# Bounding the number of outstanding row scatters on the GpSimd queue in the expert dispatch

A Trainium2 kernel in raw Bass, reviewed for correctness before it was run.

## The reference

~~~python
import numpy as np
import jax
import jax.numpy as jnp
def _softmax(x, axis=-1):
    return jax.nn.softmax(x, axis=axis)
def _gelu(x):
    return jax.nn.gelu(x, approximate=True)
def _silu(x):
    return jax.nn.silu(x)
def _sigmoid(x):
    return jax.nn.sigmoid(x)
def _layernorm(x, axis=-1, eps=1e-05):
    m = jnp.mean(x, axis=axis, keepdims=True)
    v = jnp.var(x, axis=axis, keepdims=True)
    return (x - m) / jnp.sqrt(v + eps)
def _scatter_add(tgt, idx, src, axis=0):
    return tgt.at[idx].add(src)
def _segment_sum(src, seg, n):
    return jax.ops.segment_sum(src, seg, n)
kernel_name = 'mk_decoder_preln_d1_seqx_r4_f0cea7'
def setup_inputs(seed: int=0):
    np.random.seed(seed)
    _w = jnp.asarray
    def _rec_inputs():
        import jax
        import jax.numpy as jnp
        _rk = jax.random.key(seed)
        x = -0.000125 + 0.9999 * jax.random.normal(jax.random.fold_in(_rk, 1), (4, 1024, 256), jnp.float32)
        _lenS = 1024 - jax.random.randint(jax.random.fold_in(_rk, 7), (4,), 0, max(1, 1024 // 4) + 1, jnp.int32)
        _lenS2 = 77 - jax.random.randint(jax.random.fold_in(_rk, 8), (4,), 0, max(1, 77 // 4) + 1, jnp.int32)
        _ctx_768P = jax.random.normal(jax.random.fold_in(_rk, 11), (4, 16, 192), jnp.float32)
        _ctx_768c = jax.random.dirichlet(jax.random.fold_in(_rk, 511), 0.3 * jnp.ones((16,), jnp.float32), (4, 77))
        _ctx_768t = jnp.einsum('bsk,bkd->bsd', _ctx_768c, _ctx_768P)
        _ctx_768t = _ctx_768t * jax.lax.rsqrt(jnp.mean(jnp.square(_ctx_768t)) + 1e-12) * 0.953939
        ctx_768 = 0.00272024 + 0.999456 * (_ctx_768t + 0.3 * jax.random.normal(jax.random.fold_in(_rk, 611), (4, 77, 192), jnp.float32))
        return (x, ctx_768)
    x, ctx_768 = _rec_inputs()
    def _L0_attn_setup():
        import jax, jax.numpy as jnp
        import numpy as np
        B, T, D_MODEL = (2, 128, 256)
        D_INNER, D_HEAD, D_CONV = (512, 64, 4)
        N_HEADS, D_STATE = (32, 32)
        DT_MIN, DT_MAX, K_MAX, EPS = (0.0001, 0.1, 0.5, 1e-08)
        def _forward(x, W_in, dw_weight, dw_bias, W_bc, W_out, skip, A_log, dt_bias):
            Bsz, Tlen, D = x.shape
            DI, K = dw_weight.shape
            H, N = A_log.shape
            DH = DI // H
            proj = jnp.einsum('btd,od->bto', x, W_in)
            gate = proj[..., :DI]
            value_raw = proj[..., DI:2 * DI]
            params = proj[..., 2 * DI:].reshape(Bsz, Tlen, H, 2)
            xp = jnp.pad(value_raw, ((0, 0), (K - 1, 0), (0, 0)))
            conv = dw_bias + sum((xp[:, k:k + Tlen, :] * dw_weight[:, k] for k in range(K)))
            value = jax.nn.silu(conv)
            dt = jnp.clip(jax.nn.softplus(params[..., 0] + dt_bias), DT_MIN, DT_MAX)
            kd = K_MAX * jax.nn.sigmoid(params[..., 1])
            A = jnp.exp(A_log)
            bc = jnp.einsum('bti,oi->bto', value, W_bc).reshape(Bsz, Tlen, H, 4, N)
            bc = bc / (jnp.sqrt(jnp.sum(bc * bc, axis=-1, keepdims=True)) + EPS)
            Bz, Bx, Cz, Cx = (bc[..., 0, :], bc[..., 1, :], bc[..., 2, :], bc[..., 3, :])
            u = value.reshape(Bsz, Tlen, H, DH)
            def step(carry, inp):
                z, s = carry
                u_t, dt_t, k_t, Bz_t, Bx_t, Cz_t, Cx_t = inp
                dtE = dt_t[:, :, None, None]
                S = 1.0 / (1.0 + dt_t[..., None] * k_t[..., None] + (dt_t * dt_t)[..., None] * A)
                z = S[..., None] * (z - dtE * A[None, :, :, None] * s + dtE * (Bz_t[..., None] * u_t[:, :, None, :]))
                s = s + dtE * z + dtE * (Bx_t[..., None] * u_t[:, :, None, :])
                y = jnp.einsum('bhn,bhnd->bhd', Cz_t, z) + jnp.einsum('bhn,bhnd->bhd', Cx_t, s)
                return ((z, s), y)
            tm = lambda a: jnp.moveaxis(a, 1, 0)
            init = (jnp.zeros((Bsz, H, N, DH), x.dtype), jnp.zeros((Bsz, H, N, DH), x.dtype))
            _, ys = jax.lax.scan(step, init, (tm(u), tm(dt), tm(kd), tm(Bz), tm(Bx), tm(Cz), tm(Cx)))
            y = jnp.moveaxis(ys, 0, 1).reshape(Bsz, Tlen, DI)
            y = (y + skip * value) * jax.nn.silu(gate)
            return jnp.einsum('bti,oi->bto', y, W_out)
        key = jax.random.key(seed)
        ks = jax.random.split(key, 8)
        n = lambda k, sh, s=1.0: jax.random.normal(k, sh, jnp.float32) * s
        return {'x': n(ks[0], (B, T, D_MODEL)), 'W_in': n(ks[1], (2 * D_INNER + N_HEADS * 2, D_MODEL), D_MODEL ** (-0.5)), 'dw_weight': n(ks[2], (D_INNER, D_CONV), D_CONV ** (-0.5)), 'dw_bias': n(ks[3], (D_INNER,), 0.1), 'W_bc': n(ks[4], (N_HEADS * 4 * D_STATE, D_INNER), D_INNER ** (-0.5)), 'W_out': n(ks[5], (D_MODEL, D_INNER), D_INNER ** (-0.5)), 'skip': jnp.ones((D_INNER,), jnp.float32), 'A_log': n(ks[6], (N_HEADS, D_STATE), 0.5), 'dt_bias': n(ks[7], (N_HEADS,), 0.5)}
    _L0_attn_all = _L0_attn_setup()
    _L0_attn_in = {k: v for k, v in _L0_attn_all.items() if k in ('W_in', 'dw_weight', 'dw_bias', 'W_bc', 'W_out', 'skip', 'A_log', 'dt_bias')}
    del _L0_attn_all
    def _L0_xattn_setup():
        import jax, jax.numpy as jnp
        import numpy as np
        N_HEADS = 16
        DIM_EMBED = 256
        DIM_CROSS = 192
        DIM_HEAD = DIM_EMBED // N_HEADS
        key = jax.random.key(seed)
        ks = jax.random.split(key, 10)
        B, Sq, Sk = (8, 1024, 77)
        s_e = 1.0 / np.sqrt(DIM_EMBED)
        s_c = 1.0 / np.sqrt(DIM_CROSS)
        return {'x': jax.random.normal(ks[0], (B, Sq, DIM_EMBED), jnp.float32), 'y': jax.random.normal(ks[1], (B, Sk, DIM_CROSS), jnp.float32), 'wq': jax.random.normal(ks[2], (DIM_EMBED, DIM_EMBED), jnp.float32) * s_e, 'bq': jax.random.normal(ks[3], (DIM_EMBED,), jnp.float32) * 0.01, 'wk': jax.random.normal(ks[4], (DIM_CROSS, DIM_EMBED), jnp.float32) * s_c, 'bk': jax.random.normal(ks[5], (DIM_EMBED,), jnp.float32) * 0.01, 'wv': jax.random.normal(ks[6], (DIM_CROSS, DIM_EMBED), jnp.float32) * s_c, 'bv': jax.random.normal(ks[7], (DIM_EMBED,), jnp.float32) * 0.01, 'wo': jax.random.normal(ks[8], (DIM_EMBED, DIM_EMBED), jnp.float32) * s_e, 'bo': jax.random.normal(ks[9], (DIM_EMBED,), jnp.float32) * 0.01}
    _L0_xattn_all = _L0_xattn_setup()
    _L0_xattn_in = {k: v for k, v in _L0_xattn_all.items() if k in ('wq', 'bq', 'wk', 'bk', 'wv', 'bv', 'wo', 'bo')}
    del _L0_xattn_all
    def _L0_ffn_setup():
        import jax, jax.numpy as jnp
        import numpy as np
        D_MODEL = 256
        D_FF = 1024
        NUM_M = 2
        E_ROUTER = 8 * NUM_M - 1
        D_FF_R = D_FF // NUM_M
        TOP_K = NUM_M * 2 - 1
        B, T = (2, 512)
        def _expert_stack(x, W1, b1, W2, b2):
            h = jax.nn.gelu(jnp.einsum('btd,edf->ebtf', x, W1) + b1[:, None, None, :], approximate=False)
            return jnp.einsum('ebtf,efd->ebtd', h, W2) + b2[:, None, None, :]
        key = jax.random.key(seed)
        ks = jax.random.split(key, 12)
        s = lambda fan_in: 1.0 / np.sqrt(fan_in)
        x = jax.random.normal(ks[0], (B, T, D_MODEL), dtype=jnp.float32)
        sW1 = jax.random.uniform(ks[1], (1, D_MODEL, D_FF), jnp.float32, -s(D_MODEL), s(D_MODEL))
        sb1 = jax.random.uniform(ks[2], (1, D_FF), jnp.float32, -s(D_MODEL), s(D_MODEL))
        sW2 = jax.random.uniform(ks[3], (1, D_FF, D_MODEL), jnp.float32, -s(D_FF), s(D_FF))
        sb2 = jax.random.uniform(ks[4], (1, D_MODEL), jnp.float32, -s(D_FF), s(D_FF))
        rW1 = jax.random.uniform(ks[5], (E_ROUTER, D_MODEL, D_FF_R), jnp.float32, -s(D_MODEL), s(D_MODEL))
        rb1 = jax.random.uniform(ks[6], (E_ROUTER, D_FF_R), jnp.float32, -s(D_MODEL), s(D_MODEL))
        rW2 = jax.random.uniform(ks[7], (E_ROUTER, D_FF_R, D_MODEL), jnp.float32, -s(D_FF_R), s(D_FF_R))
        rb2 = jax.random.uniform(ks[8], (E_ROUTER, D_MODEL), jnp.float32, -s(D_FF_R), s(D_FF_R))
        gW = jax.random.uniform(ks[9], (D_MODEL, E_ROUTER), jnp.float32, -s(D_MODEL), s(D_MODEL))
        gb = jax.random.uniform(ks[10], (E_ROUTER,), jnp.float32, -s(D_MODEL), s(D_MODEL))
        return {'x': x, 'sW1': sW1, 'sb1': sb1, 'sW2': sW2, 'sb2': sb2, 'rW1': rW1, 'rb1': rb1, 'rW2': rW2, 'rb2': rb2, 'gW': gW, 'gb': gb}
    _L0_ffn_all = _L0_ffn_setup()
    _L0_ffn_in = {k: v for k, v in _L0_ffn_all.items() if k in ('sW1', 'sb1', 'sW2', 'sb2', 'rW1', 'rb1', 'rW2', 'rb2', 'gW', 'gb')}
    del _L0_ffn_all
    return {'x': x, 'ctx_768': ctx_768, 'L0_attn_W_in': _L0_attn_in['W_in'], 'L0_attn_dw_weight': _L0_attn_in['dw_weight'], 'L0_attn_dw_bias': _L0_attn_in['dw_bias'], 'L0_attn_W_bc': _L0_attn_in['W_bc'], 'L0_attn_W_out': _L0_attn_in['W_out'], 'L0_attn_skip': _L0_attn_in['skip'], 'L0_attn_A_log': _L0_attn_in['A_log'], 'L0_attn_dt_bias': _L0_attn_in['dt_bias'], 'L0_xattn_wq': _L0_xattn_in['wq'], 'L0_xattn_bq': _L0_xattn_in['bq'], 'L0_xattn_wk': _L0_xattn_in['wk'], 'L0_xattn_bk': _L0_xattn_in['bk'], 'L0_xattn_wv': _L0_xattn_in['wv'], 'L0_xattn_bv': _L0_xattn_in['bv'], 'L0_xattn_wo': _L0_xattn_in['wo'], 'L0_xattn_bo': _L0_xattn_in['bo'], 'L0_ffn_sW1': _L0_ffn_in['sW1'], 'L0_ffn_sb1': _L0_ffn_in['sb1'], 'L0_ffn_sW2': _L0_ffn_in['sW2'], 'L0_ffn_sb2': _L0_ffn_in['sb2'], 'L0_ffn_rW1': _L0_ffn_in['rW1'], 'L0_ffn_rb1': _L0_ffn_in['rb1'], 'L0_ffn_rW2': _L0_ffn_in['rW2'], 'L0_ffn_rb2': _L0_ffn_in['rb2'], 'L0_ffn_gW': _L0_ffn_in['gW'], 'L0_ffn_gb': _L0_ffn_in['gb']}
def reference(x, ctx_768, L0_attn_W_in, L0_attn_dw_weight, L0_attn_dw_bias, L0_attn_W_bc, L0_attn_W_out, L0_attn_skip, L0_attn_A_log, L0_attn_dt_bias, L0_xattn_wq, L0_xattn_bq, L0_xattn_wk, L0_xattn_bk, L0_xattn_wv, L0_xattn_bv, L0_xattn_wo, L0_xattn_bo, L0_ffn_sW1, L0_ffn_sb1, L0_ffn_sW2, L0_ffn_sb2, L0_ffn_rW1, L0_ffn_rb1, L0_ffn_rW2, L0_ffn_rb2, L0_ffn_gW, L0_ffn_gb):
    import jax
    import jax.numpy as jnp
    def _L0_attn_ref(x, W_in, dw_weight, dw_bias, W_bc, W_out, skip, A_log, dt_bias):
        import jax, jax.numpy as jnp
        import numpy as np
        B, T, D_MODEL = (2, 128, 256)
        D_INNER, D_HEAD, D_CONV = (512, 64, 4)
        N_HEADS, D_STATE = (32, 32)
        DT_MIN, DT_MAX, K_MAX, EPS = (0.0001, 0.1, 0.5, 1e-08)
        def _forward(x, W_in, dw_weight, dw_bias, W_bc, W_out, skip, A_log, dt_bias):
            Bsz, Tlen, D = x.shape
            DI, K = dw_weight.shape
            H, N = A_log.shape
            DH = DI // H
            proj = jnp.einsum('btd,od->bto', x, W_in)
            gate = proj[..., :DI]
            value_raw = proj[..., DI:2 * DI]
            params = proj[..., 2 * DI:].reshape(Bsz, Tlen, H, 2)
            xp = jnp.pad(value_raw, ((0, 0), (K - 1, 0), (0, 0)))
            conv = dw_bias + sum((xp[:, k:k + Tlen, :] * dw_weight[:, k] for k in range(K)))
            value = jax.nn.silu(conv)
            dt = jnp.clip(jax.nn.softplus(params[..., 0] + dt_bias), DT_MIN, DT_MAX)
            kd = K_MAX * jax.nn.sigmoid(params[..., 1])
            A = jnp.exp(A_log)
            bc = jnp.einsum('bti,oi->bto', value, W_bc).reshape(Bsz, Tlen, H, 4, N)
            bc = bc / (jnp.sqrt(jnp.sum(bc * bc, axis=-1, keepdims=True)) + EPS)
            Bz, Bx, Cz, Cx = (bc[..., 0, :], bc[..., 1, :], bc[..., 2, :], bc[..., 3, :])
            u = value.reshape(Bsz, Tlen, H, DH)
            def step(carry, inp):
                z, s = carry
                u_t, dt_t, k_t, Bz_t, Bx_t, Cz_t, Cx_t = inp
                dtE = dt_t[:, :, None, None]
                S = 1.0 / (1.0 + dt_t[..., None] * k_t[..., None] + (dt_t * dt_t)[..., None] * A)
                z = S[..., None] * (z - dtE * A[None, :, :, None] * s + dtE * (Bz_t[..., None] * u_t[:, :, None, :]))
                s = s + dtE * z + dtE * (Bx_t[..., None] * u_t[:, :, None, :])
                y = jnp.einsum('bhn,bhnd->bhd', Cz_t, z) + jnp.einsum('bhn,bhnd->bhd', Cx_t, s)
                return ((z, s), y)
            tm = lambda a: jnp.moveaxis(a, 1, 0)
            init = (jnp.zeros((Bsz, H, N, DH), x.dtype), jnp.zeros((Bsz, H, N, DH), x.dtype))
            _, ys = jax.lax.scan(step, init, (tm(u), tm(dt), tm(kd), tm(Bz), tm(Bx), tm(Cz), tm(Cx)))
            y = jnp.moveaxis(ys, 0, 1).reshape(Bsz, Tlen, DI)
            y = (y + skip * value) * jax.nn.silu(gate)
            return jnp.einsum('bti,oi->bto', y, W_out)
        return _forward(x, W_in, dw_weight, dw_bias, W_bc, W_out, skip, A_log, dt_bias)
    def _L0_xattn_ref(x, y, wq, bq, wk, bk, wv, bv, wo, bo):
        import jax, jax.numpy as jnp
        import numpy as np
        N_HEADS = 16
        DIM_EMBED = 256
        DIM_CROSS = 192
        DIM_HEAD = DIM_EMBED // N_HEADS
        B, Sq, E = x.shape
        H, D = (N_HEADS, DIM_HEAD)
        q = (x @ wq + bq).reshape(B, Sq, H, D).transpose(0, 2, 1, 3)
        k = (y @ wk + bk).reshape(B, -1, H, D).transpose(0, 2, 1, 3)
        v = (y @ wv + bv).reshape(B, -1, H, D).transpose(0, 2, 1, 3)
        scores = jnp.einsum('bhqd,bhkd->bhqk', q, k) / jnp.sqrt(jnp.asarray(D, x.dtype))
        attn = jax.nn.softmax(scores, axis=-1)
        out = jnp.einsum('bhqk,bhkd->bhqd', attn, v)
        out = out.transpose(0, 2, 1, 3).reshape(B, Sq, E)
        return out @ wo + bo
    def _L0_ffn_ref(x, sW1, sb1, sW2, sb2, rW1, rb1, rW2, rb2, gW, gb):
        import jax, jax.numpy as jnp
        import numpy as np
        D_MODEL = 256
        D_FF = 1024
        NUM_M = 2
        E_ROUTER = 8 * NUM_M - 1
        D_FF_R = D_FF // NUM_M
        TOP_K = NUM_M * 2 - 1
        B, T = (2, 512)
        def _expert_stack(x, W1, b1, W2, b2):
            h = jax.nn.gelu(jnp.einsum('btd,edf->ebtf', x, W1) + b1[:, None, None, :], approximate=False)
            return jnp.einsum('ebtf,efd->ebtd', h, W2) + b2[:, None, None, :]
        shared_enc = _expert_stack(x, sW1, sb1, sW2, sb2).sum(0)
        weights = jax.nn.softmax(x @ gW + gb, axis=-1)
        topv, topi = jax.lax.top_k(weights, TOP_K)
        gated = (jax.nn.one_hot(topi, E_ROUTER, dtype=weights.dtype) * topv[..., None]).sum(axis=-2)
        router_out = _expert_stack(x, rW1, rb1, rW2, rb2)
        router_enc = jnp.einsum('ebtd,bte->btd', router_out, gated)
        return shared_enc + router_enc + x
    x = x + _L0_attn_ref(_layernorm(x, axis=-1), L0_attn_W_in, L0_attn_dw_weight, L0_attn_dw_bias, L0_attn_W_bc, L0_attn_W_out, L0_attn_skip, L0_attn_A_log, L0_attn_dt_bias)
    x = x + _L0_xattn_ref(_layernorm(x, axis=-1), ctx_768, L0_xattn_wq, L0_xattn_bq, L0_xattn_wk, L0_xattn_bk, L0_xattn_wv, L0_xattn_bv, L0_xattn_wo, L0_xattn_bo)
    x = x + _L0_ffn_ref(_layernorm(x, axis=-1), L0_ffn_sW1, L0_ffn_sb1, L0_ffn_sW2, L0_ffn_sb2, L0_ffn_rW1, L0_ffn_rb1, L0_ffn_rW2, L0_ffn_rb2, L0_ffn_gW, L0_ffn_gb)
    return x
_drawn_inputs = setup_inputs
def setup_inputs(seed=0):
    import zlib
    import numpy as np
    out = dict(_drawn_inputs(seed))
    spreads = {'L0_attn_skip': (1.0, 0.2)}
    factors = {'L0_attn_dt_bias': 8.0,
     'L0_xattn_bq': 8.0,
     'L0_xattn_bk': 8.0,
     'L0_xattn_bv': 7.001,
     'L0_xattn_bo': 6.605,
     'L0_ffn_sb1': 8.0,
     'L0_ffn_sb2': 7.063,
     'L0_ffn_rW1': 2.923,
     'L0_ffn_rb1': 8.0,
     'L0_ffn_rW2': 2.766,
     'L0_ffn_rb2': 8.0,
     'L0_ffn_gW': 3.006,
     'L0_ffn_gb': 8.0}
    for name, (base, spread) in spreads.items():
        noise = np.random.default_rng([zlib.crc32(name.encode()), seed]).standard_normal(out[name].shape)
        drawn = base * np.exp(spread * noise) if base else spread * noise
        out[name] = jnp.asarray(drawn.astype(out[name].dtype))
    for name, factor in factors.items():
        out[name] = (out[name] * factor).astype(out[name].dtype)
    return out
~~~

## The kernel before

This version passed the check below.

Parts that the change does not touch are left out, as marked.

~~~python
from contextlib import ExitStack
import numpy as np
import concourse.bass as bass
from concourse import mybir
F32 = mybir.dt.float32
I32 = mybir.dt.int32
ALU = mybir.AluOpType
ACT = mybir.ActivationFunctionType
AX = mybir.AxisListType
P = 128
B, T, DM = 4, 1024, 256
NTOK = B * T
DI, H, N, DH = 512, 32, 32, 16
KCONV = 4
L = 64
CH = 4
UT = CH * L
NU = NTOK // UT
TT = UT // P
NT = NTOK // P
UPB = T // UT
G, J = 8, 4
LANES = G * CH
EPS_LN, EPS_BC = 1e-5, 1e-8
SMALLEST = 1e-30
DT_MIN, DT_MAX, Y_MAX = 1e-4, 0.1, 0.106
# ... lines 27 to 31 left out
def constants():
# ... lines 33 to 42 left out
    c["pick"] = np.tile(((np.arange(P) % 32)[:, None, None] == np.arange(4)[None, :, None]).astype(np.float32),
                        (1, 1, SK))
    c["onesz"] = np.tile((np.arange(32)[None] // DQ == np.arange(2)[:, None]).astype(np.float32)[None], (SK, 1, 1))
    c["allones"] = np.ones((P, P), np.float32)
    c["before"] = (np.arange(P)[:, None] < np.arange(P)[None]).astype(np.float32)
    c["thr"] = np.tile(np.arange(NTOK // RT, dtype=np.float32)[None] * RT, (P, 1))
# ... lines 49 to 52 left out
PT = 512
NPASS = NTOK // PT
PA = PT // P
PBANKS = 5
PAD = (KCONV - 1) * B
# ... lines 58 to 68 left out
PRING = projection_order()
PIDX = {k: i for i, k in enumerate(PRING)}
def projections(nc, d, x, st, wbc):
    with ExitStack() as ctx:
        def sb(name, shape, dt=F32):
            return ctx.enter_context(nc.sbuf_tensor("p_" + name, shape, dt))
        def ps(name, shape):
            return ctx.enter_context(nc.psum_tensor("pp_" + name, shape, F32))
        def sem(name):
            return ctx.enter_context(nc.semaphore("p_" + name))
# ... lines 79 to 98 left out
        NW = 4
# ... lines 100 to 286 left out
        def _(dve):
            V = nc.vector
# ... lines 289 to 340 left out
GP = G // 2
UQ = NU // B
SLIDE = 25
TC = UT // 4
def mixer(nc, d, st, wbc, x, x1, x_out, ahead):
    with ExitStack() as ctx:
        def sb(name, shape, dt=F32):
            return ctx.enter_context(nc.sbuf_tensor(name, shape, dt))
        def ps(name, shape):
            return ctx.enter_context(nc.psum_tensor(name, shape, F32))
        def sem(name):
            return ctx.enter_context(nc.semaphore(name))
# ... lines 353 to 396 left out
        NW = 7
# ... lines 398 to 795 left out
        def _(dve):
            V = nc.vector
# ... lines 798 to 1068 left out
def attention(nc, d, x, x1, wbc, x_out, ahead):
    st = {k: nc.dram_tensor(k + "_scratch", shape, dt).ap() for k, shape, dt in (
# ... lines 1071 to 1074 left out
SK, DC = 77, 192
DQ = DM // 16
XU = 512
XNU = NTOK // XU
XA = XU // P
XF = 3
# ... lines 1081 to 1130 left out
XRING = cross_ring()
XIDX = {k: i for i, k in enumerate(XRING)}
def cross_attention(nc, x1, mv2, x_out, ahead):
    with ExitStack() as ctx:
        def sb(name, shape):
            return ctx.enter_context(nc.sbuf_tensor("x_" + name, shape, F32))
        def ps(name, shape):
            return ctx.enter_context(nc.psum_tensor("xp_" + name, shape, F32))
        def sem(name):
            return ctx.enter_context(nc.semaphore("x_" + name))
# ... lines 1141 to 1165 left out
        NW = 20
# ... lines 1167 to 1288 left out
                    b = 2 * i + a
                    pe.matmul(o[0:SK, a * DM:(a + 1) * DM], ca[:, b], wva[:], start=True, stop=False)
                    mm = pe.matmul(o[0:SK, a * DM:(a + 1) * DM], cb[:, b], wvb[:], start=False, stop=True)
                mm.then_inc(ring_full, 1)
            normed_turned(0, 0)
            normed_turned(0, 1)
            queries(0, 0)
            queries(0, 1)
            pe.wait_ge(kz_ready, 4)
            for u in range(XNU):
                more, behind = u + 1 < XNU, u > 0
                for a in range(2):
                    scores(u, a)
                    if more:
                        normed_turned(u + 1, a)
                for a in range(2):
                    scores(u, 2 + a)
                    if more:
                        queries(u + 1, a)
                largest_turned(u)
                keyed(u, 0)
                keyed(u, 1)
                valued(u, 0)
                if behind:
                    outputs(u - 1, 0)
                keyed(u, 2)
                valued(u, 1)
                if behind:
                    outputs(u - 1, 1)
                keyed(u, 3)
                valued(u, 2)
                valued(u, 3)
            for i in range(2):
                outputs(XNU - 1, i)
        @block.scalar
        def _(act):
            act.wait_ge(w_loaded, 16 * NW)
            act.wait_ge(set_ready, 2)
            def take(key):
                i = XIDX[key]
                act.wait_ge(ring_full, i + 1)
                return ring[:, i % 2, :]
            def roots(n0, n1, count):
                act.wait_ge(stat_ready, count)
                nc.scalar.activation(std[:, n0:n1], mv[:, n0:n1, 1], ACT.Sqrt, bias=epsln[:, 0:1]) \
                    .then_inc(std_ready, 1)
            def normed_turned(u, k):
                o = take(("xT", u, k))
                nc.scalar.copy(xnt[:, k, :], o).then_inc(xnt_ready, 1)
            def queries(u, m):
                o = take(("q", u, m))
                nc.scalar.activation(qt[:, u % 2, m, :], o, ACT.Identity, bias=bq[:, m:m + 1]).then_inc(qt_ready, 1)
            roots(0, XA, 1)
            for m in range(2):
                o = take(("kT", m))
                nc.scalar.activation(kraw[:, m].rearrange("p b s -> p (b s)"), o[:, 0:B * SK], ACT.Identity,
                                     bias=bk[:, m:m + 1]).then_inc(kraw_ready, 1)
            act.wait_ge(vz_zero, 1)
            for i in range(2):
                o = take(("v", i))
                for a in range(2):
                    v = o[0:SK, a * DM:(a + 1) * DM].rearrange("p (h q e) -> p h q e", q=2, e=DQ)
                    for q in range(2):
                        nc.scalar.copy(vz[:, 2 * i + a, q::2, q * DQ:(q + 1) * DQ], v[:, :, q, :]) \
                            .then_inc(vz_ready, 1)
            for k in range(2):
                normed_turned(0, k)
            for m in range(2):
                queries(0, m)
            roots(XA, XF * XA, 2)
            for u in range(XNU):
                if u == 1:
                    roots(XF * XA, NT, 3)
                if u + 1 < XNU:
                    for k in range(2):
                        normed_turned(u + 1, k)
                    for m in range(2):
                        queries(u + 1, m)
                o = take(("mT", u))
                nc.scalar.mul(mt[:], o, -1.0).then_inc(mt_ready, 1)
                for k in range(4):
                    act.wait_ge(st_full, 4 * u + k + 1)
                    if 4 * u + k >= 2:
                        act.wait_ge(o_done, 4 * u + k - 1)
                    for r in range(4):
                        nc.scalar.activation(pt[:, k % 2, r, :], sc[0:SK, r, :], ACT.Exp, scale=DQ ** -0.5) \
                            .then_inc(pt_ready, 1)
        @block.vector
        def _(dve):
            V = nc.vector
            chain = [0]
            def link(ins):
                chain[0] += 1
                ins.then_inc(chain_ready, 1)
                dve.wait_ge(chain_ready, chain[0])
            V.memset(epsln[:], EPS_LN).then_inc(set_ready, 1)
            V.memset(cb[DC - P:], 1.0).then_inc(set_ready, 1)
            V.memset(vz[:], 0.0).then_inc(vz_zero, 1)
            def stats(n0, n1):
                for n in range(n0, n1):
                    if n == 0:
                        dve.wait_ge(w_loaded, 16 * NW)
                    if n == XA:
                        dve.wait_ge(x_next, 16)
                    if n == XF * XA:
                        dve.wait_ge(x_in, 48)
                    ins = V.bn_stats(bst[:, n, :], xres[:, n, :])
                link(ins)
                for n in range(n0, n1):
                    ins = V.bn_aggr(mv[:, n, :], bst[:, n, :])
                ins.then_inc(stat_ready, 1)
            def roots(n0, n1, count):
                dve.wait_ge(std_ready, count)
                link(V.reciprocal(rstd[:, n0:n1], std[:, n0:n1]))
            def normed(u):
                if u > 0:
                    dve.wait_ge(ring_full, XIDX[("xT", u - 1, 1)] + 1)
                for a in range(XA):
                    n = XA * u + a
                    ins = V.tensor_scalar(xn[:, a, :], xres[:, n, :], mv[:, n, 0:1], rstd[:, n:n + 1],
                                          ALU.subtract, ALU.mult)
                ins.then_inc(xn_ready, 1)
                dve.wait_ge(xn_ready, u + 1)
                xr = xres[:, XA * u:XA * u + XA, :]
                link(V.tensor_tensor(xr, xr, bob[:].unsqueeze(1).broadcast_to([P, XA, DM]), ALU.add))
            def largest(u, a):
                dve.wait_ge(s_full, 4 * u + a + 1)
                if a == 0 and u > 0:
                    dve.wait_ge(ring_full, XIDX[("mT", u - 1)] + 1)
                V.tensor_reduce(mx[:, a, :, 0:4], sc[:, :, 0:4 * SK].rearrange("p r (q k) -> p r q k", q=4),
                                AX.X, ALU.max).then_inc(mx_ready, 1)
            def divided(u, m):
                dve.wait_ge(o_done, 4 * u + 2 * m + 2)
                link(V.reciprocal(rec[:], sump[:]))
                V.tensor_tensor(ot[:, u % 2, m, :], op[:], rec[:], ALU.mult).then_inc(ot_ready, 1)
            def residual(u, i):
                dve.wait_ge(ring_full, XIDX[("out", u, i)] + 1)
                n = XA * u + 2 * i
                V.tensor_tensor(xres[:, n:n + 2, :], ring[:, XIDX[("out", u, i)] % 2, :]
                                .rearrange("p (a m) -> p a m", a=2), xres[:, n:n + 2, :], ALU.add) \
                    .then_inc(x2_ready, 1)
            def next_stats(u, i, count):
                dve.wait_ge(x2_ready, 2 * u + i + count)
                n0, n1 = XA * u + 2 * i, XA * u + 2 * (i + count)
                for n in range(n0, n1):
                    ins = V.bn_stats(bst2[:, n, :], xres[:, n, :])
                link(ins)
                for n in range(n0, n1):
                    V.bn_aggr(mv2[:, n, :], bst2[:, n, :])
            stats(0, XA)
            V.memset(mx[:], 0.0)
            V.memset(rec[:], 0.0)
            roots(0, XA, 1)
            normed(0)
            for m in range(2):
                dve.wait_ge(kraw_ready, m + 1)
                for par in range(2):
                    V.tensor_scalar(kz[:, :, m, par, :], kraw[:, m], parity[:, par:par + 1], None, ALU.mult) \
                        .then_inc(kz_ready, 1)
            stats(XA, XF * XA)
            roots(XA, XF * XA, 2)
            normed(1)
            for u in range(XNU):
                for a in range(XA):
                    largest(u, a)
                if u > 0:
                    divided(u - 1, 1)
                if u == 0:
                    stats(XF * XA, NT)
                if u == 1:
                    roots(XF * XA, NT, 3)
                if u + 2 < XNU:
                    normed(u + 2)
                if u > 0:
                    residual(u - 1, 0)
                divided(u, 0)
                if u > 0:
                    residual(u - 1, 1)
                    next_stats(u - 1, 0, 2)
            divided(XNU - 1, 1)
            for i in range(2):
                residual(XNU - 1, i)
                next_stats(XNU - 1, i, 1)
NE, TOPK, FF = 15, 3, 512
RT = 256
NRT = (TOPK * NTOK + NE * (RT - 1)) // RT
NROW = (NRT + 2) * RT
XP = 24
XW = DM + 2
NFILL = 16
ZR = NROW // P // NFILL
NB = NTOK // 512
def experts(nc, d, xres, mv, out, xnt):
    with ExitStack() as ctx:
        def sb(name, shape, dt=F32):
            return ctx.enter_context(nc.sbuf_tensor("f_" + name, shape, dt))
        def ps(name, shape):
            return ctx.enter_context(nc.psum_tensor("fp_" + name, shape, F32))
        def sem(name):
            return ctx.enter_context(nc.semaphore("f_" + name))
        xg = nc.dram_tensor("xg_scratch", (NROW, XW), F32).ap()
        ident = sb("ident", [P, P])
        before = sb("before", [P, P])
        allones = sb("allones", [P, P])
        thr = sb("thr", [P, NTOK // RT])
        tids = sb("tids", [1, NRT + 2])
        padid = sb("padid", [P, ZR], I32)
        tokid = sb("tokid", [P, NT], I32)
        gw = sb("gw", [P, 2, 32])
        gb = sb("gb", [P, 1])
        bs1 = sb("bs1", [P, 2, 4])
        ws1 = sb("ws1", [P, 2, 2, FF])
        ws2 = sb("ws2", [P, 2, 4, DM])
        b1 = sb("b1", [P, 2, 4])
        b2 = sb("b2", [NE + 1, DM])
        w1 = sb("w1", [P, 2, 2, FF])
        w2 = sb("w2", [P, 2, 4, DM])
        epsln = sb("epsln", [P, 1])
        fill = sb("fill", [P, ZR, XW])
        std = sb("std", [P, NT])
        rstd = sb("rstd", [P, NT])
        xn = sb("xn", [P, NT, XW])
        lgt = sb("lgt", [P, 2, 512])
        lg = sb("lg", [P, NT, NE])
        mx = sb("mx", [P, NT])
        sm = sb("sm", [P, NT])
        pr = sb("pr", [P, NT, XP])
        top = sb("top", [P, NT, 8])
        rest = sb("rest", [P, NT, XP])
        mask = sb("mask", [P, NT, NE])
        gate = sb("gate", [P, NT, NE + 1])
        gnext = sb("gnext", [P, 2, 4, NE + 1])
        gt = sb("gt", [NE + 1, 2, 512])
        ct = sb("ct", [P, 2, NT, NE])
        off = sb("off", [P, NT + 1, NE])
        cmp_ = sb("cmp", [P, NE, NTOK // RT])
        incl = sb("incl", [P, NE + 1])
        ntl = sb("ntl", [P, NE])
        first = sb("first", [P, NE])
        sv = sb("sv", [P, NT, NE])
        s8 = sb("s8", [P, NT, 8])
        rowid = sb("rowid", [P, NT, TOPK], I32)
        eq = sb("eq", [P, NT, NE])
        gk = sb("gk", [P, TOPK, NT])
        tcmp = sb("tcmp", [1, NRT + 2, NE])
        tef = sb("tef", [1, NRT + 2])
        te = sb("te", [1, NRT + 2], I32)
        hT = sb("hT", [P, 2, 4, 512])
        xr = sb("xr", [P, 2, 2, XW])
        meta = sb("meta", [P, 2, 2, 2])
        xrt = sb("xrt", [P, 2, 2, RT])
        yr = sb("yr", [P, 2, 2, DM])
        hp = ps("h", [P, 4, 512])
        yp = ps("y", [P, 4, 512])
        w_loaded = sem("w_loaded")
        NW = 9
        ident_in = sem("ident_in")
        ws_in = sem("ws_in")
        eps_ready = sem("eps_ready")
        std_ready = sem("std_ready")
        fill_ready = sem("fill_ready")
        filled = sem("filled")
        xn_ready = sem("xn_ready")
        tok_ready = sem("tok_ready")
        xt_full = sem("xt_full")
        xnt_ready = sem("xnt_ready")
        lgt_full = sem("lgt_full")
        lgt_ready = sem("lgt_ready")
        lg_full = sem("lg_full")
        lg_ready = sem("lg_ready")
        cent_ready = sem("cent_ready")
        prob_ready = sem("prob_ready")
        step = sem("step")
        gate_ready = sem("gate_ready")
        cum_full = sem("cum_full")
        cum_ready = sem("cum_ready")
        te_ready = sem("te_ready")
        rowid_ready = sem("rowid_ready")
        gcol_ready = sem("gcol_ready")
        scattered = sem("scattered")
        gt_full = sem("gt_full")
        gnext_ready = sem("gnext_ready")
        gt_ready = sem("gt_ready")
        h_full = sem("h_full")
        h_ready = sem("h_ready")
        y_done = sem("y_done")
        b_done = sem("b_done")
        y_used = sem("y_used")
        acc_in = sem("acc_in")
        w_in = [sem(f"w_in{i}") for i in range(2)]
        xr_in = [sem(f"xr_in{i}") for i in range(2)]
        meta_ready = sem("meta_ready")
        xrt_full = sem("xrt_full")
        xrt_ready = sem("xrt_ready")
        hr_full = sem("hr_full")
        hr_ready = sem("hr_ready")
        yr_full = sem("yr_full")
        yr_ready = sem("yr_ready")
        yr_out = [sem(f"yr_out{i}") for i in range(2)]
        xgv = xg.rearrange("(t a p) m -> t p a m", a=2, p=P)
        accv = out.rearrange("(n p) m -> p n m", p=P)
        fv = xg.rearrange("(q p a) m -> q p (a m)", q=NFILL, p=P)
        block = ctx.enter_context(nc.Block())
        @block.sync
        def _(sp):
            sp.dma_start(ident[:], d["ident"]).then_inc(ident_in, 16)
            for dst, src in ((gw[:], d["gW"].rearrange("(k p) e -> p k e", p=P)), (gb[:], d["gb"]),
                             (before[:], d["before"]), (allones[:], d["allones"]), (thr[:], d["thr"]),
                             (tids[:], d["tids"]), (b2[:], d["b2"]), (padid[:], d["padid"]), (tokid[:], d["tokid"])):
                sp.dma_start(dst, src).then_inc(w_loaded, 16)
            for e in range(2):
                sp.dma_start(ws1[:, e], d["W1"][NE + e].rearrange("(k p) f -> p k f", p=P)).then_inc(ws_in, 16)
                sp.dma_start(ws2[:, e], d["W2"][NE + e].rearrange("(k p) f -> p k f", p=P)).then_inc(ws_in, 16)
                sp.dma_start(bs1[:, e], d["b1"][NE + e]).then_inc(ws_in, 16)
            sp.wait_ge(fill_ready, 1)
            for q in range(NFILL):
                sp.dma_start(fv[q], fill[:].rearrange("p a m -> p (a m)")).then_inc(filled, 16)
            def load_weights(t, par):
                e = sp.value_load(te[0:1, bass.ds(t, 1)], min_val=0, max_val=NE - 1)
                sp.dma_start(w1[:, par], d["W1"][bass.ds(e, 1)].rearrange("a (k p) f -> p (a k) f", p=P)) \
                    .then_inc(w_in[par], 16)
                sp.dma_start(w2[:, par], d["W2"][bass.ds(e, 1)].rearrange("a (k p) f -> p (a k) f", p=P)) \
                    .then_inc(w_in[par], 16)
                sp.dma_start(b1[:, par], d["b1"][bass.ds(e, 1)].rearrange("a p f -> p (a f)")).then_inc(w_in[par], 16)
            def load_rows(t, par):
                sp.dma_start(xr[:, par], xgv[t]).then_inc(xr_in[par], 16)
            sp.wait_ge(te_ready, 1)
            for par in range(2):
                load_weights(par, par)
            sp.wait_ge(scattered, 16 * NT * TOPK)
            for par in range(2):
                load_rows(par, par)
            for n, nb in enumerate([*range(2, NB), 0, 1]):
                sp.wait_ge(y_used, n + 3)
                sp.dma_start(accv[:, 4 * nb:4 * nb + 4, :], xres[:, 4 * nb:4 * nb + 4, :]).then_inc(acc_in, 16)
            with sp.Fori(0, NRT // 2) as i:
                for par in range(2):
                    t = 2 * i + par
                    sp.wait_ge(xrt_full, t + 1)
                    sp.wait_ge(meta_ready, t + 1)
                    load_rows(t + 2, par)
                    sp.wait_ge(yr_full, t + 3)
                    load_weights(t + 2, par)
            for par in range(2):
                sp.wait_ge(yr_out[par], 32 * (NRT // 2))
            for par in range(2):
                sp.wait_ge(xr_in[par], 16 * (NRT // 2) + 16)
                sp.wait_ge(w_in[par], 48 * (NRT // 2) + 48)
        @block.gpsimd
        def _(pool):
            pool.wait_ge(filled, 16 * NFILL)
            pool.wait_ge(xn_ready, NT)
            pool.wait_ge(tok_ready, 1)
            pool.wait_ge(rowid_ready, 1)
            for k in range(TOPK):
                if k > 0:
                    pool.wait_ge(scattered, 16 * NT * k)
                nc.gpsimd.tensor_copy(xn[:, :, DM + 1], gk[:, k, :]).then_inc(gcol_ready, 1)
                pool.wait_ge(gcol_ready, k + 1)
                for n in range(NT):
                    pool.indirect_dma_start(xg, bass.IndirectOffsetOnAxis(ap=rowid[:, n, k:k + 1], axis=0),
                                            xn[:, n, :], None).then_inc(scattered, 16)
            pool.wait_ge(acc_in, 16 * NB)
            for t in range(NRT):
                par = t % 2
                pool.wait_ge(yr_ready, t * 2 + 6)
                if t > 0:
                    pool.wait_ge(yr_out[1 - par], 32 * ((t + 1) // 2))
                for a in range(2):
                    pool.indirect_dma_start(
                        out, bass.IndirectOffsetOnAxis(ap=meta[:, par, a, 0:1].bitcast(I32), axis=0),
                        yr[:, par, a, :], None, bounds_check=NTOK - 1, oob_is_err=False,
                        compute_op=ALU.add).then_inc(yr_out[par], 16)
        @block.tensor
        def _(pe):
            pe.wait_ge(ident_in, 16)
            for i in range(NT):
                pe.wait_ge(xn_ready, i + 1)
                if i >= 2:
                    pe.wait_ge(xnt_ready, i - 1)
                for k in range(2):
                    mm = pe.transpose(hp[:, i % 2, k * P:(k + 1) * P], xn[:, i, k * P:(k + 1) * P], ident[:])
                mm.then_inc(xt_full, 1)
            pe.wait_ge(w_loaded, 16 * NW)
            for r in range(2):
                pe.wait_ge(xnt_ready, NT // 2 * (r + 1))
                for k in range(2):
                    for c in range(4):
                        t0 = (4 * r + c) * 512
                        mm = pe.matmul(yp[32 * c:32 * c + 32, 2 + r, :], gw[:, k, :], xnt[:, k, t0:t0 + 512],
                                       start=(k == 0), stop=(k == 1))
                mm.then_inc(lgt_full, 1)
            pe.wait_ge(ws_in, 96)
            def hidden(e, nb):
                s = 2 * nb + e
                for f in range(4):
                    if s > 0:
                        pe.wait_ge(h_ready, 4 * (s - 1) + f + 1)
                    for k in range(2):
                        mm = pe.matmul(hp[:, f, :], ws1[:, e, k, f * P:(f + 1) * P],
                                       xnt[:, k, nb * 512:(nb + 1) * 512], start=(k == 0), stop=(k == 1))
                    mm.then_inc(h_full, 1)
            def outputs(e, nb):
                pe.wait_ge(h_ready, 4 * (2 * nb + e) + 4)
                if e == 0 and nb >= 2:
                    pe.wait_ge(y_used, nb - 1)
                for a in range(4):
                    for f in range(4):
                        mm = pe.matmul(yp[:, 2 * (nb % 2) + a // 2, (a % 2) * DM:(a % 2 + 1) * DM],
                                       hT[:, e, f, a * P:(a + 1) * P], ws2[:, e, f, :],
                                       start=(e == 0 and f == 0 and a % 2 == 0), stop=(e == 1 and f == 3),
                                       skip_group_check=True)
                mm.then_inc(y_done, 1)
            def gates_turned(n, nb, bank):
                for a in range(4):
                    mm = pe.transpose(hp[0:NE + 1, bank, a * P:(a + 1) * P], gate[:, 4 * nb + a, :], ident[:])
                mm.then_inc(gt_full, 1)
            def gate_bias(n, nb, alone):
                pe.wait_ge(gt_ready, n + 1)
                for a in range(4):
                    mm = pe.matmul(yp[:, 2 * (nb % 2) + a // 2, (a % 2) * DM:(a % 2 + 1) * DM],
                                   gt[:, n % 2, a * P:(a + 1) * P], b2[:],
                                   start=(alone and a % 2 == 0), stop=True, skip_group_check=True)
                mm.then_inc(b_done, 1)
            hidden(0, 0)
            for r in range(2):
                pe.wait_ge(lgt_ready, r + 1)
                for a in range(4):
                    mm = pe.transpose(yp[:, r, a * P:(a + 1) * P], lgt[:, r, a * P:(a + 1) * P], ident[:])
                mm.then_inc(lg_full, 1)
            hidden(1, 0)
            pe.wait_ge(lg_ready, 2)
            outputs(0, 0)
            hidden(0, 1)
            outputs(1, 0)
            pe.wait_ge(gate_ready, 1)
            pe.wait_ge(h_ready, 12)
            flat = mask[:].rearrange("p n e -> p (n e)")
            pe.matmul(hp[:, 2, 0:NT * NE], before[:], flat, start=True, stop=True)
            pe.matmul(hp[:, 3, 0:NT * NE], allones[:], flat, start=True, stop=True).then_inc(cum_full, 1)
            pe.wait_ge(cum_ready, 2)
            hidden(1, 1)
            outputs(0, 1)
            def block_of_tokens(nb, bank, early):
                def tokens(k):
                    return xnt[:, k, bass.ds(nb * 512, 512)]
                def hidden_here(e):
                    for f in range(4):
                        if e == 1:
                            pe.wait_ge(h_ready, nb * 8 + (f + 1))
                        elif f == 3:
                            pe.wait_ge(gt_ready, nb - 1)
                        for k in range(2):
                            mm = pe.matmul(hp[:, f, :], ws1[:, e, k, f * P:(f + 1) * P], tokens(k),
                                           start=(k == 0), stop=(k == 1))
                        mm.then_inc(h_full, 1)
                def outputs_to(e, half):
                    for a in range(4):
                        for f in range(4):
                            mm = pe.matmul(yp[:, 2 * half + a // 2, (a % 2) * DM:(a % 2 + 1) * DM],
                                           hT[:, e, f, a * P:(a + 1) * P], ws2[:, e, f, :],
                                           start=(e == 0 and f == 0 and a % 2 == 0), stop=(e == 1 and f == 3),
                                           skip_group_check=True)
                    mm.then_inc(y_done, 1)
                pe.wait_ge(h_ready, nb * 8)
                pe.wait_ge(gnext_ready, nb - 1)
                for a in range(4):
                    mm = pe.transpose(hp[0:NE + 1, 3, a * P:(a + 1) * P], gnext[:, bank, a, :], ident[:])
                mm.then_inc(gt_full, 1)
                hidden_here(0)
                outputs_to(1, 1 - bank)
                if not early:
                    pe.wait_ge(gt_ready, nb - 2)
                    for a in range(4):
                        mm = pe.matmul(yp[:, 2 * (1 - bank) + a // 2, (a % 2) * DM:(a % 2 + 1) * DM],
                                       gt[:, 1 - bank, a * P:(a + 1) * P], b2[:], start=False, stop=True,
                                       skip_group_check=True)
                    mm.then_inc(b_done, 1)
                hidden_here(1)
                pe.wait_ge(h_ready, nb * 8 + 4)
                pe.wait_ge(y_used, nb - 1)
                outputs_to(0, bank)
            block_of_tokens(2, 0, True)
            block_of_tokens(3, 1, False)
            with pe.Fori(0, NB // 2 - 2) as i:
                block_of_tokens(2 * i + 4, 0, False)
                block_of_tokens(2 * i + 5, 1, False)
            pe.wait_ge(h_ready, 8 * NB)
            outputs(1, NB - 1)
            gate_bias(NB - 3, NB - 1, False)
            for nb in range(2):
                gates_turned(NB - 2 + nb, nb, nb)
            for nb in range(2):
                pe.wait_ge(y_used, NB - 1 + nb)
                gate_bias(NB - 2 + nb, nb, True)
            pe.wait_ge(y_used, NB + 2)
            pe.sem_inc(yr_full, 2)
            def turn(par):
                for k in range(2):
                    for a in range(2):
                        mm = pe.transpose(yp[:, 2 + par, k * RT + a * P:k * RT + (a + 1) * P],
                                          xr[:, par, a, k * P:(k + 1) * P], ident[:])
                mm.then_inc(xrt_full, 1)
            pe.wait_ge(xr_in[0], 16)
            turn(0)
            with pe.Fori(0, NRT // 2) as i:
                for par in range(2):
                    t = 2 * i + par
                    pe.wait_ge(xrt_ready, t + 1)
                    pe.wait_ge(w_in[par], i * 48 + 48)
                    for f in range(4):
                        pe.wait_ge(hr_ready, t * 4 + f + 1)
                        for k in range(2):
                            mm = pe.matmul(hp[:, f, 0:RT], w1[:, par, k, f * P:(f + 1) * P], xrt[:, par, k, :],
                                           start=(k == 0), stop=(k == 1))
                        mm.then_inc(hr_full, 1)
                    pe.wait_ge(xr_in[1 - par], i * 16 + (par * 16 + 16))
                    turn(1 - par)
                    pe.wait_ge(yr_ready, t * 2 + 2)
                    pe.wait_ge(hr_ready, t * 4 + 8)
                    for a in range(2):
                        for f in range(4):
                            mm = pe.matmul(yp[:, par, a * DM:(a + 1) * DM], hT[:, par, f, a * P:(a + 1) * P],
                                           w2[:, par, f, :], start=(f == 0), stop=(f == 3))
                    mm.then_inc(yr_full, 1)
        @block.scalar
        def _(act):
            act.wait_ge(eps_ready, 1)
            nc.scalar.activation(std[:], mv[:, :, 1], ACT.Sqrt, bias=epsln[:, 0:1]).then_inc(std_ready, 1)
            for i in range(NT):
                act.wait_ge(xt_full, i + 1)
                nc.scalar.copy(xnt[:, :, i * P:(i + 1) * P], hp[:, i % 2, 0:2 * P].rearrange("p (k t) -> p k t", k=2)) \
                    .then_inc(xnt_ready, 1)
            act.wait_ge(w_loaded, 16 * NW)
            for r in range(2):
                act.wait_ge(lgt_full, r + 1)
                nc.scalar.activation(lgt[:, r, :], yp[:, 2 + r, :], ACT.Identity, bias=gb[:, 0:1]).then_inc(lgt_ready, 1)
            act.wait_ge(ws_in, 96)
            def hidden(e, nb):
                if nb > 0:
                    act.wait_ge(y_done, 2 * (nb - 1) + e + 1)
                for f in range(4):
                    act.wait_ge(h_full, 4 * (2 * nb + e) + f + 1)
                    nc.scalar.activation(hT[:, e, f, :], hp[:, f, :], ACT.Gelu,
                                         bias=bs1[:, e, f:f + 1]).then_inc(h_ready, 1)
            def gates_turned(n, bank):
                act.wait_ge(gt_full, n + 1)
                if n >= 2:
                    act.wait_ge(b_done, n - 1)
                nc.scalar.copy(gt[:, n % 2, :], hp[0:NE + 1, bank, :]).then_inc(gt_ready, 1)
            hidden(0, 0)
# ... lines 1840 to 1882 left out
        def _(dve):
            V = nc.vector
# ... lines 1885 to 1982 left out
def program(nc, d, out):
    x1 = nc.dram_tensor("x1_scratch", (NTOK, DM), F32).ap()
    with nc.sbuf_tensor("wbc", [P, 4, G, 4, P], F32) as wbc, nc.semaphore("x1_out") as x_out, \
            nc.semaphore("cross_loaded") as loaded:
        ahead = CrossOperands(wbc, loaded)
        attention(nc, d, d["x"].rearrange("b t m -> (b t) m"), x1, wbc, x_out, ahead)
        with nc.sbuf_tensor("mv2", [P, NT, 2], F32) as mv2:
            cross_attention(nc, x1, mv2, x_out, ahead)
            experts(nc, d, ahead.xres, mv2, out, ahead.spare.rearrange("p (k t) -> p k t", k=2))
def layouts(inputs):
# ... lines 1993 to 2007 left out
    r["dt_bias_b"] = np.tile(np.asarray(inputs["L0_attn_dt_bias"])[rows], B)[:, None]
# ... lines 2009 to 2012 left out
    r["bo"] = np.tile(np.asarray(inputs["L0_xattn_bo"])[None], (P, 1))
# ... lines 2014 to 2026 left out
def kernel(**inputs):
# ... lines 2028 to 2033 left out
    for name, a in layouts(inputs).items():
        arrays[f"in_{name}_dram"] = a
        args[name] = nc.dram_tensor(f"in_{name}_dram", a.shape, _mybir.dt.from_np(a.dtype), kind="ExternalInput").ap()
    out = nc.dram_tensor("out_0_dram", (B, T, DM), F32, kind="ExternalOutput").ap()
# ... lines 2038 to 2041 left out
~~~

## The change

The expert stage scatters each token's normalised row into `xg_scratch` once for each of its three chosen experts, as 96 indirect DMAs of 128 rows issued from GpSimd. The change limits how many of these are outstanding: from the fourth onward, each scatter first waits until the one three places earlier has been counted on `scattered`. `FLIGHT = 3` keeps descriptor pressure on the software queue bounded while still overlapping a few transfers. Destinations, data and the final total that the loader waits for stay as they were.

~~~diff
--- before.py
+++ after.py
@@ -1475,8 +1475,9 @@
 NROW = (NRT + 2) * RT
 XP = 24
 XW = DM + 2
 NFILL = 16
+FLIGHT = 3
 ZR = NROW // P // NFILL
 NB = NTOK // 512
 def experts(nc, d, xres, mv, out, xnt):
     with ExitStack() as ctx:
@@ -1645,8 +1646,11 @@
                     pool.wait_ge(scattered, 16 * NT * k)
                 nc.gpsimd.tensor_copy(xn[:, :, DM + 1], gk[:, k, :]).then_inc(gcol_ready, 1)
                 pool.wait_ge(gcol_ready, k + 1)
                 for n in range(NT):
+                    m = NT * k + n
+                    if m >= FLIGHT:
+                        pool.wait_ge(scattered, 16 * (m - FLIGHT + 1))
                     pool.indirect_dma_start(xg, bass.IndirectOffsetOnAxis(ap=rowid[:, n, k:k + 1], axis=0),
                                             xn[:, n, :], None).then_inc(scattered, 16)
             pool.wait_ge(acc_in, 16 * NB)
             for t in range(NRT):
~~~

## The check

The check is the build for the chip, then a run in the instruction-level simulator with its race detector on. The run must end, and the outputs must be finite and agree with the reference within bounds. The ways it can end:

A. it passes
B. a data race: two accesses to the same memory (SBUF, PSUM or DRAM) that nothing orders, a PSUM bank conflict among them
C. a semaphore race: a wait that different increments can meet, or an increment or clear that is not ordered with a wait and can change what the wait sees
D. deadlock or hang: instructions wait on each other for ever, whether the build finds the cycle, the simulator stops, or the run times out
E. NaN or inf turns up in an output or on the way
F. wrong values: finite, but they differ from the reference by more than the check allows
G. a read of memory that was never written or still holds another tile's data, or an access out of bounds
H. the build refuses the kernel: no space, an operand or instruction that the hardware rules do not allow, or a check of the builder such as low-precision accumulation
I. the chip stops the program with an error

## The review, before the run

**Scope.** Only the GpSimd stream changes. With NT = 32 and TOPK = 3, `m` runs 0..95, and 93 new waits on `scattered` are added. Each DMA still adds 16, so the total is still 1536.

**Deadlock: safe.** At `m`, the wait needs 16·(m−2), and `m` scatters have already been issued, which will supply 16·m. Nothing later is needed. `sp.wait_ge(scattered, 16 * NT * TOPK)` still meets 1536.

**Buffers: safe.**
- `xn[:, :, DM + 1]` is rewritten by `tensor_copy` only after `pool.wait_ge(scattered, 16 * NT * k)`. At that point exactly 32·k scatters have been issued, so that wait needs every increment.
- The scatters write `xg` only after `filled` reaches 16·NFILL. SP reads it only after the full 1536.
- `rowid` is ordered by `rowid_ready`, and `xn` by `xn_ready`, `tok_ready` and `gcol_ready`.
- The new wait adds order and removes none, so no memory race appears.

**Shapes, values, build: safe.** No operand changes. The largest new threshold is 16·93 = 1488, below a value already in use. Numerics are untouched.

**The semaphore itself: doubtful.** Every earlier wait on `scattered` asks for the whole of what has been issued: 512, 1024, 1536. Only one set of increments can meet such a wait.

The new wait is different. At k = 0, n = 3 the code waits for 16 while scatters 0, 1 and 2 may all be in flight on the same semaphore, worth up to 48. Sixteen can be all of scatter 0, all of scatter 1, or 6 + 5 + 5 from the three. At `m` = 10 the threshold is 128. Scatters 0..9 can supply 160, and 7, 8 and 9 may all still be open.

For k > 0, the first three waits (n = 0..2) are already covered by the full wait on 16·NT·k. From n = 3 the ambiguity returns. That gives 29 ambiguous waits per pass, 87 in all.

Queue order does not close this. The Trainium skill's page "DMA: Bandwidth & Descriptors" says that a DMA runs over up to 16 engines that finish independently, each posting its own +1. It adds that two DMAs in flight sharing a semaphore can meet a threshold before the earlier one has landed. Its remedy is one semaphore per in-flight slot. All scatters being issued by GpSimd orders their issue, not their completion increments.

Other double-buffered transfers of this stage follow that remedy. `w_in`, `xr_in` and `yr_out` are pairs indexed by parity. `yr_out` also counts GpSimd indirect DMAs, and its wait `32 * ((t + 1) // 2)` asks for everything issued so far on that semaphore. The new code drops this discipline.

No data depends on the early wait, because it is only a throttle. The values would therefore be right if the run finished. A detector that asks whether a wait can be met by different increments would still object, most likely at the first throttled scatter, `m` = 3. A pass requires the detector to treat one software queue's completions as ordered, or to ignore waits that guard no memory. Nothing in the code establishes either.

A sound throttle would use `FLIGHT` semaphores, scatter `m` on semaphore `m % FLIGHT`. Each would be waited to its full issued count before the next scatter on it, with the whole-pass waits summed over the three.

**Least trust:** `pool.wait_ge(scattered, 16 * (m - FLIGHT + 1))`.

Chances: A 19%, B 3%, C 73%, D 2%, E 0.5%, F 0.5%, G 0.5%, H 1%, I 0.5%.

Forecast: C.

## The result

The version failed with a semaphore race.

~~~text
SemaphoreRace: Pool (I-36155) waits for semaphore $217 f_scattered >= 16, which can be met by Pool (I-36146) (incremented it to 16) and also by Pool (I-36152) (incremented it to 48): on hardware the wait may pass after either.
~~~

## The repair

A later version passed the same check. Against the failing version:

~~~diff
--- before.py
+++ after.py
@@ -1560,19 +1560,19 @@
         cent_ready = sem("cent_ready")
         prob_ready = sem("prob_ready")
         step = sem("step")
         gate_ready = sem("gate_ready")
         cum_full = sem("cum_full")
         cum_ready = sem("cum_ready")
         te_ready = sem("te_ready")
         rowid_ready = sem("rowid_ready")
         gcol_ready = sem("gcol_ready")
-        scattered = sem("scattered")
+        scattered = [sem(f"scattered{i}") for i in range(FLIGHT)]
         gt_full = sem("gt_full")
         gnext_ready = sem("gnext_ready")
         gt_ready = sem("gt_ready")
         h_full = sem("h_full")
         h_ready = sem("h_ready")
         y_done = sem("y_done")
         b_done = sem("b_done")
         y_used = sem("y_used")
         acc_in = sem("acc_in")
@@ -1610,19 +1610,20 @@
                     .then_inc(w_in[par], 16)
                 sp.dma_start(w2[:, par], d["W2"][bass.ds(e, 1)].rearrange("a (k p) f -> p (a k) f", p=P)) \
                     .then_inc(w_in[par], 16)
                 sp.dma_start(b1[:, par], d["b1"][bass.ds(e, 1)].rearrange("a p f -> p (a f)")).then_inc(w_in[par], 16)
             def load_rows(t, par):
                 sp.dma_start(xr[:, par], xgv[t]).then_inc(xr_in[par], 16)
             sp.wait_ge(te_ready, 1)
             for par in range(2):
                 load_weights(par, par)
-            sp.wait_ge(scattered, 16 * NT * TOPK)
+            for i in range(FLIGHT):
+                sp.wait_ge(scattered[i], 16 * len(range(i, NT * TOPK, FLIGHT)))
             for par in range(2):
                 load_rows(par, par)
             for n, nb in enumerate([*range(2, NB), 0, 1]):
                 sp.wait_ge(y_used, n + 3)
                 sp.dma_start(accv[:, 4 * nb:4 * nb + 4, :], xres[:, 4 * nb:4 * nb + 4, :]).then_inc(acc_in, 16)
             with sp.Fori(0, NRT // 2) as i:
                 for par in range(2):
                     t = 2 * i + par
                     sp.wait_ge(xrt_full, t + 1)
@@ -1637,27 +1638,28 @@
                 sp.wait_ge(w_in[par], 48 * (NRT // 2) + 48)
         @block.gpsimd
         def _(pool):
             pool.wait_ge(filled, 16 * NFILL)
             pool.wait_ge(xn_ready, NT)
             pool.wait_ge(tok_ready, 1)
             pool.wait_ge(rowid_ready, 1)
             for k in range(TOPK):
                 if k > 0:
-                    pool.wait_ge(scattered, 16 * NT * k)
+                    for i in range(FLIGHT):
+                        pool.wait_ge(scattered[i], 16 * len(range(i, NT * k, FLIGHT)))
                 nc.gpsimd.tensor_copy(xn[:, :, DM + 1], gk[:, k, :]).then_inc(gcol_ready, 1)
                 pool.wait_ge(gcol_ready, k + 1)
                 for n in range(NT):
                     m = NT * k + n
                     if m >= FLIGHT:
-                        pool.wait_ge(scattered, 16 * (m - FLIGHT + 1))
+                        pool.wait_ge(scattered[m % FLIGHT], 16 * (m // FLIGHT))
                     pool.indirect_dma_start(xg, bass.IndirectOffsetOnAxis(ap=rowid[:, n, k:k + 1], axis=0),
-                                            xn[:, n, :], None).then_inc(scattered, 16)
+                                            xn[:, n, :], None).then_inc(scattered[m % FLIGHT], 16)
             pool.wait_ge(acc_in, 16 * NB)
             for t in range(NRT):
                 par = t % 2
                 pool.wait_ge(yr_ready, t * 2 + 6)
                 if t > 0:
                     pool.wait_ge(yr_out[1 - par], 32 * ((t + 1) // 2))
                 for a in range(2):
                     pool.indirect_dma_start(
                         out, bass.IndirectOffsetOnAxis(ap=meta[:, par, a, 0:1].bitcast(I32), axis=0),
~~~

## Why

**The fault.** The change adds one wait, `pool.wait_ge(scattered, 16 * (m - FLIGHT + 1))`. It sits in front of scatters that all end in `.then_inc(scattered, 16)` on the same semaphore.

The first time it runs is k = 0, n = 3, so `m` = 3 and the threshold is 16·(3 − 3 + 1) = 16. By then scatters 0, 1 and 2 have been issued with no wait between them. Together they bring the semaphore to 48.

The wait means "scatter 0 is done", but the semaphore only holds a sum. Any 16 of those 48 increments satisfy it.

The tool's message has these numbers. It names the wait on `f_scattered >= 16`, which only `m` = 3 produces. It names one instruction that "incremented it to 16", the first scatter in the simulated order. It names another that "incremented it to 48", the third. The wait may pass after either.

**Why the earlier waits were accepted.** The version before waited on `scattered` only for 512, 1024 and 1536. Each was everything issued up to that point, so no other set of increments could reach it. That version passed.

**The repair.** `scattered` becomes `FLIGHT` semaphores. Scatter `m` increments `scattered[m % FLIGHT]` and first waits on the same one for `16 * (m // FLIGHT)`.

Exactly m // 3 scatters have been issued on that semaphore before scatter `m`. The last of them is `m` − 3. The threshold is therefore the full issued count, and only the completion of all of them meets it. The list declaration, the indexed increment and the indexed wait together remove the fault.

The other edits carry the totals over to the split semaphores.
- The pass-boundary wait becomes three waits: 11, 11 and 10 scatters at k = 1, and 22, 21 and 21 at k = 2. These sum to 32 and 64.
- SP waits for 32 scatters on each semaphore, 96 in all.
- These edits do not cure the ambiguity, but without them the old guards for `tensor_copy` and `load_rows` would be lost.

`FLIGHT = 3` itself is unchanged.

This cures the fault and does not merely silence the check. After each wait, scatter `m` − 3 really is finished, so at most three are outstanding once `m` is issued. In the failing version scatters 0, 1 and 2 could each be part done when the fourth was issued.

**Not settled.** The report shows one wait. By arithmetic 86 others have the same shape (n = 3..31 of each pass, less the one reported), but no run shows them flagged. The message does not say why the third scatter is printed and not the second. The version before passed the check without the throttle, and no run shows whether a chip needs it.

## On a chip

The early pass can happen on a chip: the Trainium skill's page "DMA: Bandwidth & Descriptors" says that DMAs in flight on one semaphore can fill a threshold before the earlier one has landed. By the code no data is at risk, because no buffer is reused or read behind this wait and the full-count waits still guard `xn` and `xg`. What would be lost is the limit of three scatters outstanding, and nothing shown says whether that limit matters there.

## The review in hindsight

The review chose the right letter and named the right line and trip. The deciding step was to compare the threshold with everything that could be in flight: "Sixteen can be all of scatter 0, all of scatter 1, or 6 + 5 + 5 from the three." The tool reported that wait, at threshold 16 against a possible 48.

Setting it beside the old waits of 512, 1024 and 1536, and beside the parity pairs such as `yr_out`, showed why the existing code was accepted. The step "All scatters being issued by GpSimd orders their issue, not their completion increments" closed the tempting argument for a pass.

The proposed fix matches the repair in its main part. One phrase is loose: "with the whole-pass waits summed over the three". A wait names one semaphore, so the repair waits on each of the three separately for its own count. The count of 87 ambiguous waits follows from the code, but the run confirms only the first.

## What to carry to other kernels

When a wait is added to limit how many DMAs are outstanding, add up every increment that could have been issued on that semaphore by then. If the sum exceeds the threshold and no earlier wait has already covered that threshold, the wait does not identify which DMA finished, even when one engine issues them all in order. Give each in-flight slot its own semaphore, wait for the full count issued on it, and recompute every other wait that used the old total. A wait that guards no data is still held to this rule by the race check.
